# A change to a kernel

A Trainium2 kernel in raw Bass. Each change is traced through the code before it is run; then its result is given, and at the end why.

## The kernel

This version passes the check below.

~~~python
from contextlib import ExitStack
import concourse.bass as bass
from concourse import mybir
F32 = mybir.dt.float32
I32 = mybir.dt.int32
ALU = mybir.AluOpType
ACT = mybir.ActivationFunctionType
def build_tower(nc, dense, ids, tables, w_top1, b_top1, w_top2, b_top2, w_top3, w1, b1, w2, b2, out, gram_rows):
    B, DC = dense.shape
    NF = len(tables)
    K = tables[0].shape[1]
    H = w1.shape[0]
    N1, N2 = w_top1.shape[1], w_top2.shape[1]
    P = 128
    Q = P // K
    NA, NU, NT = 13, 8, 5
    NB = NU + NT
    U0, T0 = NA, NA + NU
    def n_pairs(n):
        return n * (n + 1) // 2
    PA, PB, PT = n_pairs(NA), n_pairs(NB), n_pairs(NT)
    ONE_ROW = PA
    T_ROW = PA + 1
    CUBIC_ROWS = T_ROW + PT
    ROWS = (PB, CUBIC_ROWS + NA)
    L0, L1 = 1 + NA + NU, NF
    COLS = L0 + L1
    WRAP_A, WRAP_T = NA // 2, NT // 2
    SLOT_B = NA + WRAP_A
    SLOT_T = SLOT_B + NB + NU
    SLOTS = SLOT_B + 2 * NB + WRAP_T
    SLOT_L = WRAP_A
    l_order = [(WRAP_A + i) % NA for i in range(NA)] + list(range(NA, NF))
    C_BB = 0
    C_AA = C_BB + PB
    C_B1 = C_AA + PA
    C_TT = C_B1 + 1
    C_AB = C_TT + PT
    C_TU = C_AB + NA * NB
    C_UU = C_TU + NT * NU
    RW = C_UU + NU * NU
    UB = 16
    UNITS = 4
    BT = P // Q
    HB = 256
    BLOCKS = B // HB - 1
    QUAD = 4
    GRAMS = NA * NF
    NG = -(-GRAMS // P)
    GC = -(-GRAMS // NG)
    VR = max(PB, CUBIC_ROWS)
    C1, C2 = N1 // P, N2 // P
    FILLS_T = BT // QUAD * 2
    VOFF = [(0, l_order[i]) for i in range(NA + NU)] + [(1, f) for f in l_order]
    NV = len(VOFF)
    assert K == 32 and NF == NA + NB and NA % 2 and NB % 2 and NT % 2 and H == P
    assert RW <= 512 and COLS == NV + 1 and NG == 3 and NA == NB and C_AA + VR <= RW
    with ExitStack() as ctx:
        def sb(name, shape, dt=F32):
            return ctx.enter_context(nc.sbuf_tensor(name, shape, dt))
        def sem(name):
            return ctx.enter_context(nc.semaphore(name))
        moments = sb("moments", [P, COLS * HB])
        cubic_w = sb("cubic_w", [VR, NV, H])
        pairs = sb("pairs", [P, UNITS, UB, sum(ROWS)])
        block_e = sb("block_e", [P, UNITS, UB, Q, 1 + NF])
        rows_e = sb("rows_e", [P, 2, NF * K])
        emb_t = sb("emb_t", [P, SLOTS, BT])
        late = sb("late", [P, NB * RW])
        gram_w = sb("gram_w", [GC, NG + 1, H])
        wt1 = sb("wt1", [P, 3, N1])
        wt2 = sb("wt2", [P, C1, N2])
        wt3 = sb("wt3", [P, C2])
        dense_y = sb("dense_y", [P, B])
        dense_t = dense_y[0:DC, :]
        y_all = dense_y[32:33, :]
        ids_all = sb("ids_all", [P, B // P, NF], I32)
        ids_now = sb("ids_now", [P, 2, NF], I32)
        ident = sb("ident", [P, P])
        bias1 = sb("bias1", [P, C1])
        bias2 = sb("bias2", [P, C2])
        bias_in = sb("bias_in", [P, 2])
        bias_z = sb("bias_z", [P, 2])
        ring = [ctx.enter_context(nc.psum_tensor(f"ring{i}", [P, 512], F32)) for i in range(4)]
        z_bank = [ctx.enter_context(nc.psum_tensor(f"z_bank{i}", [P, 512], F32)) for i in range(2)]
        h2_bank = [ctx.enter_context(nc.psum_tensor(f"h2_bank{i}", [P, 512], F32)) for i in range(2)]
        class Region:
            def __init__(self, base):
                self.base, self.at = base, 0
            def take(self, n):
                self.at += n
                return self.base[:, self.at - n:self.at]
            def take3(self, c, n):
                return self.take(c * n).rearrange("p (c n) -> p c n", n=n)
        pre = Region(moments)
        w1_raw = pre.take(NF * NF)
        w2_raw = pre.take(H * NF)
        w2_t = pre.take(NF * H)
        w1_sym = pre.take(RW)
        gram_w_rows = pre.take(GRAMS)
        dense_rows = pre.take3(B // P, DC)
        cin_a = pairs[:, 2:4].rearrange("p u b r -> p (u b r)")[:, 0:NA * RW]
        cin_b = late[:, 0:NB * RW]
        layers = Region(late)
        gram = layers.take3(NG, HB)
        z_sb = layers.take3(2, HB)
        h1_sb = layers.take3(C1, HB)
        h2_sb = layers.take3(C2, HB)
        def cin(f):
            return (cin_a, f * RW) if f < NA else (cin_b, (f - NA) * RW)
        pairs_flat = [pairs[:, u].rearrange("p b r -> p (b r)") for u in range(UNITS)]
        block_flat = [block_e[:, u].rearrange("p b q f -> p (b q f)") for u in range(UNITS)]
        RS = sum(ROWS)
        QS = 1 + NF
        emb = emb_t[:].rearrange("p s b -> p (s b)")
        def view(base, off, *dims):
            return bass.AP(base.tensor, base.offset + off, [list(base.ap[0])] + [list(d) for d in dims])
        ids_in = sem("ids_in")
        w1_in, w2_in, b_in, dense_in = sem("w1_in"), sem("w2_in"), sem("b_in"), sem("dense_in")
        mlp_w_in = sem("mlp_w_in")
        gathered = [sem("gathered0"), sem("gathered1")]
        gram_out, gram_in = sem("gram_out"), sem("gram_in")
        y_out = sem("y_out")
        ident0, ident_ready, ids_copied = sem("ident0"), sem("ident_ready"), sem("ids_copied")
        ids_passed = sem("ids_passed")
        slot_free = sem("slot_free")
        emb_ready = sem("emb_ready")
        unit_ready = sem("unit_ready")
        w1_sym_ready, gram_rows_ready = sem("w1_sym_ready"), sem("gram_rows_ready")
        sym_step, cin_w_ready, bias_ready = sem("sym_step"), sem("cin_w_ready"), sem("bias_ready")
        begun = sem("begun")
        ring_full = sem("ring_full")
        z_full, h2_full, y_full = sem("z_full"), sem("h2_full"), sem("y_full")
        ring_drained = sem("ring_drained")
        z_ready, h2_ready, y_ready = sem("z_ready"), sem("h2_ready"), sem("y_ready")
        n_w2t = -(-NF // 4)
        n_dense = B // 512
        n_v = -(-NV // 4)
        first_gw = n_w2t
        first_dense = first_gw + 1
        first_cin = first_dense + n_dense
        first_main = first_cin + NF
        first_v = first_main + FILLS_T
        FILLS_B = 2 * FILLS_T + C1
        assert FILLS_B % 4 == 0 and (FILLS_T + C1) % 4 == 0 and n_v % 4 == 0
        CONSTS0 = UNITS + UNITS * Q + 2
        CONSTS = CONSTS0 + 2
        UNIT_OPS = 4 + Q
        def full_block(i, before_v=False):
            return dict(fills=i * FILLS_B + (0 if before_v else n_v), units=i * 4, blocks=i, tile=i * 2, tiles=2)
        def tile_block(i):
            return dict(fills=BLOCKS * FILLS_B + n_v + i * (FILLS_T + C1), units=BLOCKS * 4 + i * 2, blocks=BLOCKS + i,
                        tile=BLOCKS * 2 + i, tiles=1)
        def dense_at(at, w):
            return slice(at, at + w) if isinstance(at, int) else bass.ds(at, w)
        N_SYM = sum(1 + 2 * (n // 2) for n in (NA, NB, NT)) + 4
        N_FIRST = sum(1 + 2 * (n // 2) for n in (NA, NB)) + NT + NB - 1
        N_SECOND = sum(2 * (n // 2) for n in (NA, NB)) + NT - 1
        def rotations(n, d):
            return [(0, n, 0)] if d == 0 else [(0, n - d, 0), (n - d, d, n)]
        block = ctx.enter_context(nc.Block())
        @block.sync
        def _(sp):
            sp.dma_start(ids_all[:], ids.rearrange("(t p) f -> p t f", p=P)).then_inc(ids_in, 16)
            sp.dma_start(w2_raw, w2.rearrange("h i l -> h (i l)")).then_inc(w2_in, 16)
            sp.dma_start(w1_raw, w1.rearrange("h i j -> h (i j)")).then_inc(w1_in, 16)
            sp.dma_start(bias_in[:, 0:1], b1.rearrange("(h a) -> h a", a=1)).then_inc(b_in, 16)
            sp.dma_start(bias_in[:, 1:2], b2.rearrange("(h a) -> h a", a=1)).then_inc(b_in, 16)
            sp.dma_start(dense_rows, dense.rearrange("(t p) c -> p t c", p=P)).then_inc(dense_in, 16)
            sp.dma_start(wt1[:, 0:2, :], w_top1[0:2 * P, :].rearrange("(c p) n -> p c n", p=P)).then_inc(mlp_w_in, 16)
            sp.dma_start(wt1[0:DC, 2, :], w_top1[2 * P:2 * P + DC, :]).then_inc(mlp_w_in, 16)
            sp.dma_start(wt2[:], w_top2.rearrange("(c p) n -> p c n", p=P)).then_inc(mlp_w_in, 16)
            with nc.allow_non_contiguous_dma(reason="small vectors onto the partitions"):
                sp.dma_start(wt3[:], w_top3.rearrange("(c p) a -> p (c a)", p=P)).then_inc(mlp_w_in, 16)
                sp.dma_start(bias1[:], b_top1.rearrange("(c p) -> p c", p=P)).then_inc(mlp_w_in, 16)
                sp.dma_start(bias2[:], b_top2.rearrange("(c p) -> p c", p=P)).then_inc(mlp_w_in, 16)
            def stack_gram(k):
                w = k["tiles"] * P
                sp.wait_ge(ring_drained, k["fills"] + first_main + k["tiles"] * FILLS_T)
                src = view(moments[CUBIC_ROWS:ROWS[1]], L0 * HB, [HB, NF], [1, w])
                sp.dma_start(gram_rows[:, :, 0:w], src).then_inc(gram_out, 16)
                sp.wait_ge(gram_out, k["blocks"] * 16 + 16)
                rows = gram_rows.rearrange("i l b -> (i l) b")
                for c in range(NG):
                    n = min(GC, GRAMS - c * GC)
                    sp.dma_start(gram[0:n, c, 0:w], rows[c * GC:c * GC + n, 0:w]).then_inc(gram_in, 16)
            with sp.Fori(0, BLOCKS) as i:
                stack_gram(full_block(i))
            for i in range(2):
                stack_gram(tile_block(i))
            sp.wait_ge(y_ready, BLOCKS + 2)
            sp.dma_start(out.rearrange("b a -> a b"), y_all).then_inc(y_out, 16)
            sp.wait_ge(y_out, 16)
        @block.gpsimd
        def _(pool):
            nc.gpsimd.memset(ident[:], 0.0).then_inc(ident0, 1)
            pool.wait_ge(ident0, 1)
            nc.gpsimd.affine_select(out=ident[:], in_=ident[:], pattern=[[-1, P]], compare_op=ALU.not_equal,
                                    fill=1.0, base=0, channel_multiplier=1).then_inc(ident_ready, 1)
            pool.sem_inc(slot_free, 2)
            pool.wait_ge(ids_in, 16)
            with pool.Fori(0, B // P // 2) as pair:
                for slot in range(2):
                    pool.wait_ge(slot_free, pair * 2 + slot + 1)
                    nc.gpsimd.tensor_copy(ids_now[:, slot, :], ids_all[:, bass.ds(pair * 2 + slot, 1), :]).then_inc(ids_copied, 1)
                    pool.wait_ge(ids_copied, pair * 2 + slot + 1)
                    pool.sem_inc(ids_passed, 1)
                    for f in range(NF):
                        nc.gpsimd.indirect_dma_start(
                            out=rows_e[:, slot, f * K:(f + 1) * K], out_offset=None, in_=tables[f],
                            in_offset=bass.IndirectOffsetOnAxis(ap=ids_now[:, slot, f:f + 1], axis=0),
                        ).then_inc(gathered[slot], 16)
        @block.vector
        def _(dve):
            def add(dst, a, b, signal):
                nc.vector.tensor_tensor(dst, a, b, ALU.add).then_inc(signal, 1)
            def copy(dst, src, signal):
                nc.vector.tensor_copy(dst, src).then_inc(signal, 1)
            def ones_row(u):
                nc.vector.memset(pairs[:, u, :, PB + ONE_ROW:PB + ONE_ROW + 1], 1.0).then_inc(unit_ready, 1)
            for u in range(UNITS):
                nc.vector.memset(block_e[:, u], 0.0).then_inc(unit_ready, 1)
            dve.wait_ge(unit_ready, UNITS)
            for u in range(UNITS):
                for q in range(Q):
                    nc.vector.memset(block_e[q * K:(q + 1) * K, u, :, q, 0:1], 1.0).then_inc(unit_ready, 1)
            for u in range(2):
                ones_row(u)
            dve.wait_ge(w1_in, 16)
            dve.wait_ge(b_in, 32)
            for at, n, f0 in ((C_BB, NB, U0), (C_AA, NA, 0), (C_TT, NT, T0)):
                copy(view(w1_sym, at, [1, n]), view(w1_raw, f0 * (NF + 1), [NF + 1, n]), w1_sym_ready)
                for d in range(1, n // 2 + 1):
                    for i, m, wrap in rotations(n, d):
                        a, b = f0 + i, f0 + i + d - wrap
                        add(view(w1_sym, at + d * n + i, [1, m]), view(w1_raw, a * NF + b, [NF + 1, m]),
                            view(w1_raw, b * NF + a, [NF + 1, m]), w1_sym_ready)
            copy(view(w1_sym, C_B1, [1, 1]), bias_in[:, 0:1], w1_sym_ready)
            add(view(w1_sym, C_AB, [NB, NA], [1, NB]), view(w1_raw, U0, [NF, NA], [1, NB]),
                view(w1_raw, U0 * NF, [1, NA], [NF, NB]), w1_sym_ready)
            add(view(w1_sym, C_TU, [NU, NT], [1, NU]), view(w1_raw, T0 * NF + U0, [NF, NT], [1, NU]),
                view(w1_raw, U0 * NF + T0, [1, NT], [NF, NU]), w1_sym_ready)
            copy(view(w1_sym, C_UU, [NU, NU], [1, NU]), view(w1_raw, U0 * NF + U0, [NF, NU], [1, NU]), w1_sym_ready)
            first = NA - WRAP_A
            copy(view(gram_w_rows, 0, [NF, NA], [1, first]), view(w1_raw, WRAP_A, [NF, NA], [1, first]), gram_rows_ready)
            copy(view(gram_w_rows, first, [NF, NA], [1, WRAP_A]), view(w1_raw, 0, [NF, NA], [1, WRAP_A]), gram_rows_ready)
            add(view(gram_w_rows, NA, [NF, NA], [1, NB]), view(w1_raw, U0, [NF, NA], [1, NB]),
                view(w1_raw, U0 * NF, [1, NA], [NF, NB]), gram_rows_ready)
            nc.vector.tensor_scalar(bias_z[:], bias_in[:], float(K), None, ALU.mult).then_inc(bias_ready, 1)
            def fold(dst, src, signal):
                add(dst, dst, src, signal)
            def cin_view(f, column, *dims):
                part, at = cin(f)
                return view(part, at + column, *dims)
            def first_pass(sig):
                for n, at, own0, l0, nl, ls, xs in ((NA, C_AA, 0, U0, NB, 1, NB), (NB, C_BB, U0, 0, NA, NB, 1)):
                    for d in range(n // 2 + 1):
                        for i, m, wrap in rotations(n, d):
                            j = i + d - wrap
                            fold(cin_view(l0, at + d * n + i, [RW, nl], [1, m]),
                                 cin_view(own0 + j, C_AB + i * xs, [ls, nl], [RW + xs, m]), sig)
                for d in range(NT):
                    fold(tu_cell(d), cin_view(T0 + d, C_TU, [1, NU], [RW + NU, NT - d]), sig)
                for e in range(1, NB):
                    u_lo, u_hi = max(0, NU - e), min(NU - 1, NB - 1 - e)
                    at = e * NB + u_lo if e <= NB // 2 else (NB - e) * NB + e + u_lo
                    m = u_hi - u_lo + 1
                    fold(cin_view(U0, C_BB + at, [RW, NU], [1, m]),
                         cin_view(U0 + e + u_lo, C_UU + u_lo, [NU, NU], [RW + 1, m]), sig)
            def tu_cell(d):
                at = d * NB + NU if d <= NB // 2 else (NB - d) * NB + NU + d
                return cin_view(U0, C_BB + at, [RW, NU], [1, NT - d])
            def second_pass(sig):
                for n, at, own0, l0, nl, ls, xs in ((NA, C_AA, 0, U0, NB, 1, NB), (NB, C_BB, U0, 0, NA, NB, 1)):
                    for d in range(1, n // 2 + 1):
                        for i, m, wrap in rotations(n, d):
                            j = i + d - wrap
                            fold(cin_view(l0, at + d * n + i, [RW, nl], [1, m]),
                                 cin_view(own0 + i, C_AB + j * xs, [ls, nl], [RW + xs, m]), sig)
                for d in range(1, NT):
                    fold(tu_cell(d), cin_view(T0, C_TU + d * NU, [1, NU], [RW + NU, NT - d]), sig)
            def tile_units(slot, gathers, made, tiles):
                dve.wait_ge(gathered[slot], gathers)
                dve.wait_ge(unit_ready, made)
                for dst, f, n, signal in ((0, 0, NA, emb_ready), (NA, 0, WRAP_A, emb_ready), (SLOT_B, U0, NB, emb_ready),
                                          (SLOT_B + NB, U0, NB, emb_ready), (SLOT_B + 2 * NB, T0, WRAP_T, slot_free)):
                    nc.vector.transpose(view(emb, dst * BT, [1, n * BT]),
                                        rows_e[:, slot, f * K:(f + n) * K]).then_inc(signal, 1)
                dve.wait_ge(emb_ready, tiles * 4 + 4)
                dve.wait_ge(slot_free, tiles + 3)
            def make_unit(u, h):
                b0 = h * UB
                pb, be = pairs_flat[u], block_flat[u]
                for at, n, s in ((0, NB, SLOT_B), (PB, NA, 0), (PB + T_ROW, NT, SLOT_T)):
                    nc.vector.tensor_tensor(
                        view(pb, at, [RS, UB], [n, n // 2 + 1], [1, n]),
                        view(emb, s * BT + b0, [1, UB], [0, n // 2 + 1], [BT, n]),
                        view(emb, s * BT + b0, [1, UB], [BT, n // 2 + 1], [BT, n]),
                        ALU.mult).then_inc(unit_ready, 1)
                copy(view(pb, PB + CUBIC_ROWS, [RS, UB], [1, NA]), view(emb, b0, [1, UB], [BT, NA]), unit_ready)
                for q in range(Q):
                    part = slice(q * K, (q + 1) * K)
                    copy(view(be[part], q * QS + 1, [Q * QS, UB], [1, NF]),
                         view(emb[part], SLOT_L * BT + b0, [1, UB], [BT, NF]), unit_ready)
            tile_units(0, 16 * NF, CONSTS0, 0)
            for h in range(2):
                make_unit(h, h)
            dve.wait_ge(ring_drained, first_cin + NF)
            first_pass(sym_step)
            dve.wait_ge(sym_step, N_FIRST)
            second_pass(cin_w_ready)
            dve.wait_ge(ring_drained, first_v + n_v)
            for u in range(2, UNITS):
                ones_row(u)
            tile_units(1, 16 * NF, CONSTS + 2 * UNIT_OPS, 1)
            for h in range(2):
                make_unit(2 + h, h)
            with dve.Fori(1, B // P // 2) as pair:
                for slot in range(2):
                    tile_units(slot, pair * (16 * NF) + 16 * NF, pair * (4 * UNIT_OPS) + CONSTS + slot * 2 * UNIT_OPS,
                               pair * 2 + slot)
                    for h in range(2):
                        u = slot * 2 + h
                        dve.wait_ge(begun, pair * 5 + u + 1)
                        make_unit(u, h)
        @block.tensor
        def _(pe):
            fill = [0]
            def ring_bank():
                n = fill[0]
                fill[0] += 1
                if n >= 4:
                    pe.wait_ge(ring_drained, n - 3)
                return ring[n % 4]
            pe.wait_ge(ident_ready, 1)
            pe.wait_ge(w2_in, 16)
            w2v = w2_raw.rearrange("h (i l) -> h i l", l=NF)
            for c in range(n_w2t):
                bank = ring_bank()
                for f in range(4 * c, min(4 * c + 4, NF)):
                    mm = nc.tensor.transpose(bank[:, (f % 4) * H:(f % 4 + 1) * H], w2v[:, :, f], ident[:])
                    if f % 4 == 0 and c < UNITS:
                        mm.then_inc(begun, 1)
                mm.then_inc(ring_full, 1)
            pe.wait_ge(gram_rows_ready, 3)
            pe.wait_ge(w1_sym_ready, N_SYM)
            bank = ring_bank()
            for c in range(NG):
                n = min(GC, GRAMS - c * GC)
                nc.tensor.transpose(bank[0:n, c * H:(c + 1) * H], gram_w_rows[:, c * GC:c * GC + n], ident[:])
            nc.tensor.transpose(bank[0:PB, NG * H:(NG + 1) * H], w1_sym[:, C_BB:C_BB + PB], ident[:]).then_inc(ring_full, 1)
            pe.wait_ge(dense_in, 16)
            for c in range(n_dense):
                bank = ring_bank()
                for t in range(4):
                    mm = nc.tensor.transpose(bank[0:DC, t * P:(t + 1) * P], dense_rows[:, c * 4 + t, :], ident[:])
                mm.then_inc(ring_full, 1)
            for f in range(NF):
                bank = ring_bank()
                nc.tensor.matmul(bank[:, 0:RW], w2_t[:, f * H:(f + 1) * H], w1_sym,
                                 start=True, stop=True).then_inc(ring_full, 1)
            def transpose_cubic():
                pe.wait_ge(cin_w_ready, N_SECOND)
                for c in range(n_v):
                    n = first_v + c
                    bank = ring[n % 4]
                    pe.wait_ge(ring_drained, n - 3)
                    for v in range(4 * c, min(4 * c + 4, NV)):
                        g, f = VOFF[v]
                        part, at = cin(f)
                        at += C_BB if g == 0 else C_AA
                        mm = nc.tensor.transpose(bank[0:VR, (v % 4) * H:(v % 4 + 1) * H], part[:, at:at + VR], ident[:])
                    mm.then_inc(ring_full, 1)
            def unit_moments(k, tile_n, u, h, consts=CONSTS):
                pe.wait_ge(unit_ready, k["units"] * UNIT_OPS + (tile_n * 2 + h + 1) * UNIT_OPS + consts)
                for quad in range(UB // QUAD):
                    for g in range(2):
                        n = first_main + tile_n * FILLS_T + h * (FILLS_T // 2) + quad * 2 + g
                        bank = ring[n % 4]
                        pe.wait_ge(ring_drained, k["fills"] + n - 3)
                        cols = L0 if g == 0 else L1
                        for b in range(quad * QUAD, (quad + 1) * QUAD):
                            at = b % QUAD * Q * cols
                            mm = nc.tensor.matmul(bank[0:ROWS[g], at:at + Q * cols],
                                                  pairs[:, u, b, 0:PB] if g == 0 else pairs[:, u, b, PB:RS],
                                                  view(block_flat[u], b * Q * QS + g, [QS, Q], [1, cols]),
                                                  start=True, stop=True)
                            if quad == g == b == 0:
                                mm.then_inc(begun, 1)
                        mm.then_inc(ring_full, 1)
            def block_layers(k):
                w = k["tiles"] * P
                moments_done = first_main + k["tiles"] * FILLS_T
                pe.wait_ge(ring_drained, k["fills"] + moments_done)
                for v in range(NV):
                    g, f = VOFF[v]
                    rows = PB if g == 0 else (CUBIC_ROWS if f >= T0 else T_ROW)
                    mm = nc.tensor.matmul(z_bank[1][:, 0:w], cubic_w[0:rows, v, :], moments[0:rows, (v + 1) * HB:(v + 1) * HB + w],
                                          start=(v == 0), stop=(v == NV - 1))
                    if v == 0:
                        mm.then_inc(begun, 1)
                mm.then_inc(z_full, 1)
                nc.tensor.matmul(z_bank[0][:, 0:w], gram_w[0:PB, NG, :], moments[0:PB, 0:w], start=True, stop=False)
                pe.wait_ge(gram_in, k["blocks"] * (16 * NG) + 16 * NG)
                for c in range(NG):
                    rows = min(GC, GRAMS - c * GC)
                    mm = nc.tensor.matmul(z_bank[0][:, 0:w], gram_w[0:rows, c, :], gram[0:rows, c, 0:w],
                                          start=False, stop=(c == NG - 1))
                mm.then_inc(z_full, 1)
                for part in range(3):
                    if part:
                        pe.wait_ge(z_ready, k["blocks"] * 2 + part)
                    for m in range(C1):
                        bank = ring[(moments_done + m) % 4]
                        cols = slice(m * P, (m + 1) * P)
                        if part == 0:
                            lhs, rhs = wt1[0:DC, 2, cols], dense_t[:, dense_at(k["tile"] * P, w)]
                        else:
                            lhs, rhs = wt1[:, 2 - part, cols], z_sb[:, 2 - part, 0:w]
                        mm = nc.tensor.matmul(bank[:, 0:w], lhs, rhs, start=(part == 0), stop=(part == 2))
                        if part == 2:
                            mm.then_inc(ring_full, 1)
                for c in range(C1):
                    pe.wait_ge(ring_drained, k["fills"] + moments_done + c + 1)
                    for m in range(C2):
                        mm = nc.tensor.matmul(h2_bank[m][:, 0:w], wt2[:, c, m * P:(m + 1) * P], h1_sb[:, c, 0:w],
                                              start=(c == 0), stop=(c == C1 - 1))
                        if c == C1 - 1:
                            mm.then_inc(h2_full, 1)
                for c in range(C2):
                    pe.wait_ge(h2_ready, k["blocks"] * C2 + c + 1)
                    mm = nc.tensor.matmul(z_bank[1][32:33, 0:w], wt3[:, c:c + 1], h2_sb[:, c, 0:w],
                                          start=(c == 0), stop=(c == C2 - 1))
                mm.then_inc(y_full, 1)
            pe.wait_ge(mlp_w_in, 16 * 6)
            k = full_block(0, before_v=True)
            for h in range(2):
                unit_moments(k, 0, h, h, CONSTS0)
            transpose_cubic()
            k = full_block(0)
            for h in range(2):
                unit_moments(k, 1, 2 + h, h)
            block_layers(k)
            with pe.Fori(1, BLOCKS) as i:
                k = full_block(i)
                for tile in range(2):
                    for h in range(2):
                        unit_moments(k, tile, tile * 2 + h, h)
                block_layers(k)
            for i in range(2):
                k = tile_block(i)
                for h in range(2):
                    unit_moments(k, 0, i * 2 + h, h)
                block_layers(k)
        @block.scalar
        def _(act):
            def drain(n, dst, rows, cols):
                act.wait_ge(ring_full, n + 1)
                nc.scalar.activation(dst, ring[n % 4][0:rows, 0:cols], ACT.Copy).then_inc(ring_drained, 1)
            n = 0
            for c in range(n_w2t):
                w = min(4, NF - 4 * c) * H
                drain(n, w2_t[:, 4 * c * H:4 * c * H + w], P, w)
                n += 1
            act.wait_ge(ring_full, n + 1)
            for c in range(NG):
                rows = min(GC, GRAMS - c * GC)
                nc.scalar.activation(gram_w[0:rows, c, :], ring[n % 4][0:rows, c * H:(c + 1) * H], ACT.Copy)
            nc.scalar.activation(gram_w[0:PB, NG, :], ring[n % 4][0:PB, NG * H:(NG + 1) * H], ACT.Copy).then_inc(ring_drained, 1)
            n += 1
            for c in range(n_dense):
                drain(n, dense_t[:, c * 512:(c + 1) * 512], DC, 512)
                n += 1
            for f in range(NF):
                part, at = cin(f)
                drain(n, part[:, at:at + RW], P, RW)
                n += 1
            def tile_moments(k, tile_n):
                for h in range(2):
                    for quad in range(UB // QUAD):
                        for g in range(2):
                            n = first_main + tile_n * FILLS_T + h * (FILLS_T // 2) + quad * 2 + g
                            cols, rows = (L0, L1)[g], ROWS[g]
                            act.wait_ge(ring_full, k["fills"] + n + 1)
                            dst = view(moments[0:rows], g * L0 * HB + tile_n * P + h * UB + quad * QUAD, [BT, Q], [HB, cols], [1, QUAD])
                            src = view(ring[n % 4][0:rows, :], 0, [cols, Q], [1, cols], [Q * cols, QUAD])
                            nc.scalar.activation(dst, src, ACT.Copy).then_inc(ring_drained, 1)
            def block_layers(k):
                w = k["tiles"] * P
                moments_done = first_main + k["tiles"] * FILLS_T
                for c in (1, 0):
                    act.wait_ge(z_full, k["blocks"] * 2 + 2 - c)
                    nc.scalar.activation(z_sb[:, c, 0:w], z_bank[c][:, 0:w], ACT.Identity,
                                         bias=bias_z[:, c:c + 1]).then_inc(z_ready, 1)
                for m in range(C1):
                    n = moments_done + m
                    act.wait_ge(ring_full, k["fills"] + n + 1)
                    nc.scalar.activation(h1_sb[:, m, 0:w], ring[n % 4][:, 0:w], ACT.Relu,
                                         bias=bias1[:, m:m + 1]).then_inc(ring_drained, 1)
                for m in range(C2):
                    act.wait_ge(h2_full, k["blocks"] * C2 + m + 1)
                    nc.scalar.activation(h2_sb[:, m, 0:w], h2_bank[m][:, 0:w], ACT.Relu,
                                         bias=bias2[:, m:m + 1]).then_inc(h2_ready, 1)
                act.wait_ge(y_full, k["blocks"] + 1)
                nc.scalar.activation(y_all[:, dense_at(k["tile"] * P, w)], z_bank[1][32:33, 0:w], ACT.Copy).then_inc(y_ready, 1)
            act.wait_ge(bias_ready, 1)
            act.wait_ge(mlp_w_in, 16 * 6)
            tile_moments(full_block(0, before_v=True), 0)
            cw = cubic_w[:].rearrange("p v h -> p (v h)")
            for c in range(n_v):
                w = min(4, NV - 4 * c) * H
                drain(first_v + c, cw[:, 4 * c * H:4 * c * H + w], VR, w)
            k = full_block(0)
            tile_moments(k, 1)
            block_layers(k)
            with act.Fori(1, BLOCKS) as i:
                k = full_block(i)
                for tile in range(2):
                    tile_moments(k, tile)
                block_layers(k)
            for i in range(2):
                k = tile_block(i)
                tile_moments(k, 0)
                block_layers(k)
_TABLES = [f"tbl_{f}" for f in range(26)]
_INS = ["dense_ctx", "ids"] + _TABLES + ["W_top1", "b_top1", "W_top2", "b_top2", "W_top3",
                                         "L0_rec_W1", "L0_rec_b1", "L0_rec_W2", "L0_rec_b2"]
def kernel(**inputs):
    import numpy as _np
    import concourse.bacc as _bacc
    from concourse import mybir as _mybir
    from concourse.bass_utils import run_bass_kernel_spmd as _run
    nc = _bacc.Bacc("TRN2", target_bir_lowering=False, num_devices=1)
    arrays, aps = {}, {}
    for name in _INS:
        a = _np.ascontiguousarray(inputs[name])
        arrays[f"in_{name}_dram"] = a
        aps[name] = nc.dram_tensor(f"in_{name}_dram", a.shape, _mybir.dt.from_np(a.dtype), kind="ExternalInput").ap()
    out = nc.dram_tensor("out_0_dram", (inputs["dense_ctx"].shape[0], 1), _mybir.dt.float32, kind="ExternalOutput").ap()
    gram_rows = nc.dram_tensor("gram_rows", (13, 26, 256), _mybir.dt.float32, kind="Internal").ap()
    build_tower(nc, aps["dense_ctx"], aps["ids"], [aps[t] for t in _TABLES], aps["W_top1"], aps["b_top1"],
                aps["W_top2"], aps["b_top2"], aps["W_top3"], aps["L0_rec_W1"], aps["L0_rec_b1"],
                aps["L0_rec_W2"], aps["L0_rec_b2"], out, gram_rows)
    r = _run(nc, [arrays], core_ids=[0])
    return r.results[0]["out_0_dram"]
~~~

## The check

Each version is built for the chip and then run in the instruction-level simulator with its race detector on. The run must end, and the outputs must be finite and agree with the reference within bounds. A version can fail by a data race, a semaphore race, a deadlock, NaN or inf, wrong values, a read of memory that it has not written, or a refusal by the build. The simulator fills memory that was never written with NaN and refuses most reads of bytes that still belong to an earlier tile.

## Change 1, to the kernel above

~~~diff
--- before.py
+++ after.py
@@ -43,7 +43,7 @@
     UNITS = 4
     BT = P // Q
     HB = 256
-    BLOCKS = B // HB - 1
+    LAST = B // HB
     QUAD = 4
     GRAMS = NA * NF
     NG = -(-GRAMS // P)
@@ -141,18 +141,25 @@
         first_cin = first_dense + n_dense
         first_main = first_cin + NF
         first_v = first_main + FILLS_T
+        FILLS_U = FILLS_T // 2
         FILLS_B = 2 * FILLS_T + C1
-        assert FILLS_B % 4 == 0 and (FILLS_T + C1) % 4 == 0 and n_v % 4 == 0
+        assert first_main % 4 == 0 and FILLS_U % 4 == 0 and FILLS_B % 4 == 0 and n_v % 4 == 0
         CONSTS0 = UNITS + UNITS * Q + 2
         CONSTS = CONSTS0 + 2
         UNIT_OPS = 4 + Q
-        def full_block(i, before_v=False):
-            return dict(fills=i * FILLS_B + (0 if before_v else n_v), units=i * 4, blocks=i, tile=i * 2, tiles=2)
-        def tile_block(i):
-            return dict(fills=BLOCKS * FILLS_B + n_v + i * (FILLS_T + C1), units=BLOCKS * 4 + i * 2, blocks=BLOCKS + i,
-                        tile=BLOCKS * 2 + i, tiles=1)
-        def dense_at(at, w):
-            return slice(at, at + w) if isinstance(at, int) else bass.ds(at, w)
+        def start(k):
+            return first_main if is_first(k) else k * FILLS_B + (first_main + FILLS_T + n_v - FILLS_B)
+        def is_first(k):
+            return isinstance(k, int) and k == 0
+        def tiles(k):
+            return 1 if isinstance(k, int) and k in (0, LAST) else 2
+        def end(k):
+            return start(k) + (FILLS_T + n_v if is_first(k) else tiles(k) * FILLS_T + C1)
+        def layer1_fill(k):
+            return end(k) if isinstance(k, int) and k == LAST else start(k + 1) + FILLS_U
+        def batch_rows(k):
+            at, w = (0 if is_first(k) else k * HB - P), tiles(k) * P
+            return slice(at, at + w) if isinstance(k, int) else bass.ds(at, w)
         N_SYM = sum(1 + 2 * (n // 2) for n in (NA, NB, NT)) + 4
         N_FIRST = sum(1 + 2 * (n // 2) for n in (NA, NB)) + NT + NB - 1
         N_SECOND = sum(2 * (n // 2) for n in (NA, NB)) + NT - 1
@@ -175,20 +182,20 @@
                 sp.dma_start(bias1[:], b_top1.rearrange("(c p) -> p c", p=P)).then_inc(mlp_w_in, 16)
                 sp.dma_start(bias2[:], b_top2.rearrange("(c p) -> p c", p=P)).then_inc(mlp_w_in, 16)
             def stack_gram(k):
-                w = k["tiles"] * P
-                sp.wait_ge(ring_drained, k["fills"] + first_main + k["tiles"] * FILLS_T)
+                w = tiles(k) * P
+                sp.wait_ge(ring_drained, end(k))
                 src = view(moments[CUBIC_ROWS:ROWS[1]], L0 * HB, [HB, NF], [1, w])
                 sp.dma_start(gram_rows[:, :, 0:w], src).then_inc(gram_out, 16)
-                sp.wait_ge(gram_out, k["blocks"] * 16 + 16)
+                sp.wait_ge(gram_out, k * 16 + 16)
                 rows = gram_rows.rearrange("i l b -> (i l) b")
                 for c in range(NG):
                     n = min(GC, GRAMS - c * GC)
                     sp.dma_start(gram[0:n, c, 0:w], rows[c * GC:c * GC + n, 0:w]).then_inc(gram_in, 16)
-            with sp.Fori(0, BLOCKS) as i:
-                stack_gram(full_block(i))
-            for i in range(2):
-                stack_gram(tile_block(i))
-            sp.wait_ge(y_ready, BLOCKS + 2)
+            stack_gram(0)
+            with sp.Fori(1, LAST) as k:
+                stack_gram(k)
+            stack_gram(LAST)
+            sp.wait_ge(y_ready, LAST + 1)
             sp.dma_start(out.rearrange("b a -> a b"), y_all).then_inc(y_out, 16)
             sp.wait_ge(y_out, 16)
         @block.gpsimd
@@ -321,7 +328,7 @@
                                pair * 2 + slot)
                     for h in range(2):
                         u = slot * 2 + h
-                        dve.wait_ge(begun, pair * 5 + u + 1)
+                        dve.wait_ge(begun, pair * 5 - 3 + u + slot)
                         make_unit(u, h)
         @block.tensor
         def _(pe):
@@ -339,8 +346,6 @@
                 bank = ring_bank()
                 for f in range(4 * c, min(4 * c + 4, NF)):
                     mm = nc.tensor.transpose(bank[:, (f % 4) * H:(f % 4 + 1) * H], w2v[:, :, f], ident[:])
-                    if f % 4 == 0 and c < UNITS:
-                        mm.then_inc(begun, 1)
                 mm.then_inc(ring_full, 1)
             pe.wait_ge(gram_rows_ready, 3)
             pe.wait_ge(w1_sym_ready, N_SYM)
@@ -371,27 +376,25 @@
                         at += C_BB if g == 0 else C_AA
                         mm = nc.tensor.transpose(bank[0:VR, (v % 4) * H:(v % 4 + 1) * H], part[:, at:at + VR], ident[:])
                     mm.then_inc(ring_full, 1)
-            def unit_moments(k, tile_n, u, h, consts=CONSTS):
-                pe.wait_ge(unit_ready, k["units"] * UNIT_OPS + (tile_n * 2 + h + 1) * UNIT_OPS + consts)
-                for quad in range(UB // QUAD):
-                    for g in range(2):
-                        n = first_main + tile_n * FILLS_T + h * (FILLS_T // 2) + quad * 2 + g
-                        bank = ring[n % 4]
-                        pe.wait_ge(ring_drained, k["fills"] + n - 3)
-                        cols = L0 if g == 0 else L1
-                        for b in range(quad * QUAD, (quad + 1) * QUAD):
-                            at = b % QUAD * Q * cols
-                            mm = nc.tensor.matmul(bank[0:ROWS[g], at:at + Q * cols],
-                                                  pairs[:, u, b, 0:PB] if g == 0 else pairs[:, u, b, PB:RS],
-                                                  view(block_flat[u], b * Q * QS + g, [QS, Q], [1, cols]),
-                                                  start=True, stop=True)
-                            if quad == g == b == 0:
-                                mm.then_inc(begun, 1)
-                        mm.then_inc(ring_full, 1)
-            def block_layers(k):
-                w = k["tiles"] * P
-                moments_done = first_main + k["tiles"] * FILLS_T
-                pe.wait_ge(ring_drained, k["fills"] + moments_done)
+            def unit_moments(at, off, made, u):
+                pe.wait_ge(unit_ready, made)
+                for n in range(off, off + FILLS_U):
+                    quad, g = (n - off) // 2, n % 2
+                    bank = ring[n % 4]
+                    pe.wait_ge(ring_drained, at + (n - 3))
+                    cols = L0 if g == 0 else L1
+                    for b in range(quad * QUAD, (quad + 1) * QUAD):
+                        to = b % QUAD * Q * cols
+                        mm = nc.tensor.matmul(bank[0:ROWS[g], to:to + Q * cols],
+                                              pairs[:, u, b, 0:PB] if g == 0 else pairs[:, u, b, PB:RS],
+                                              view(block_flat[u], b * Q * QS + g, [QS, Q], [1, cols]),
+                                              start=True, stop=True)
+                        if n == off and b == 0:
+                            mm.then_inc(begun, 1)
+                    mm.then_inc(ring_full, 1)
+            def sums(k):
+                w = tiles(k) * P
+                pe.wait_ge(ring_drained, end(k))
                 for v in range(NV):
                     g, f = VOFF[v]
                     rows = PB if g == 0 else (CUBIC_ROWS if f >= T0 else T_ROW)
@@ -401,57 +404,67 @@
                         mm.then_inc(begun, 1)
                 mm.then_inc(z_full, 1)
                 nc.tensor.matmul(z_bank[0][:, 0:w], gram_w[0:PB, NG, :], moments[0:PB, 0:w], start=True, stop=False)
-                pe.wait_ge(gram_in, k["blocks"] * (16 * NG) + 16 * NG)
+                pe.wait_ge(gram_in, k * (16 * NG) + 16 * NG)
                 for c in range(NG):
                     rows = min(GC, GRAMS - c * GC)
                     mm = nc.tensor.matmul(z_bank[0][:, 0:w], gram_w[0:rows, c, :], gram[0:rows, c, 0:w],
                                           start=False, stop=(c == NG - 1))
                 mm.then_inc(z_full, 1)
+            def layer1(k):
+                w = tiles(k) * P
                 for part in range(3):
-                    if part:
-                        pe.wait_ge(z_ready, k["blocks"] * 2 + part)
+                    if part != 1:
+                        pe.wait_ge(z_ready, k * 2 + (1 if part == 0 else 2))
                     for m in range(C1):
-                        bank = ring[(moments_done + m) % 4]
                         cols = slice(m * P, (m + 1) * P)
                         if part == 0:
-                            lhs, rhs = wt1[0:DC, 2, cols], dense_t[:, dense_at(k["tile"] * P, w)]
+                            pe.wait_ge(ring_drained, layer1_fill(k) + (m - 3))
+                        if part == 1:
+                            lhs, rhs = wt1[0:DC, 2, cols], dense_t[:, batch_rows(k)]
                         else:
-                            lhs, rhs = wt1[:, 2 - part, cols], z_sb[:, 2 - part, 0:w]
-                        mm = nc.tensor.matmul(bank[:, 0:w], lhs, rhs, start=(part == 0), stop=(part == 2))
+                            lhs, rhs = wt1[:, 1 - part // 2, cols], z_sb[:, 1 - part // 2, 0:w]
+                        mm = nc.tensor.matmul(ring[m][:, 0:w], lhs, rhs, start=(part == 0), stop=(part == 2))
                         if part == 2:
                             mm.then_inc(ring_full, 1)
+            def layer2(k):
+                w = tiles(k) * P
                 for c in range(C1):
-                    pe.wait_ge(ring_drained, k["fills"] + moments_done + c + 1)
+                    pe.wait_ge(ring_drained, layer1_fill(k) + (c + 1))
                     for m in range(C2):
                         mm = nc.tensor.matmul(h2_bank[m][:, 0:w], wt2[:, c, m * P:(m + 1) * P], h1_sb[:, c, 0:w],
                                               start=(c == 0), stop=(c == C1 - 1))
                         if c == C1 - 1:
                             mm.then_inc(h2_full, 1)
+            def layer3(k):
+                w = tiles(k) * P
                 for c in range(C2):
-                    pe.wait_ge(h2_ready, k["blocks"] * C2 + c + 1)
-                    mm = nc.tensor.matmul(z_bank[1][32:33, 0:w], wt3[:, c:c + 1], h2_sb[:, c, 0:w],
+                    pe.wait_ge(h2_ready, k * C2 + C2)
+                    mm = nc.tensor.matmul(h2_bank[0][32:33, 0:w], wt3[:, c:c + 1], h2_sb[:, c, 0:w],
                                           start=(c == 0), stop=(c == C2 - 1))
                 mm.then_inc(y_full, 1)
+            def moments_and_layers(k):
+                prev = k - 1
+                for j in range(tiles(k) * 2):
+                    made = k * (4 * UNIT_OPS) + (CONSTS + (j - 1) * UNIT_OPS)
+                    unit_moments(start(k), j * FILLS_U + (C1 if j else 0), made, (j + 2) % UNITS)
+                    if j == 0:
+                        layer1(prev)
+                    if j == 1:
+                        layer2(prev)
+                layer3(prev)
+                sums(k)
             pe.wait_ge(mlp_w_in, 16 * 6)
-            k = full_block(0, before_v=True)
-            for h in range(2):
-                unit_moments(k, 0, h, h, CONSTS0)
+            for j in range(2):
+                unit_moments(start(0), j * FILLS_U, CONSTS0 + (j + 1) * UNIT_OPS, j)
             transpose_cubic()
-            k = full_block(0)
-            for h in range(2):
-                unit_moments(k, 1, 2 + h, h)
-            block_layers(k)
-            with pe.Fori(1, BLOCKS) as i:
-                k = full_block(i)
-                for tile in range(2):
-                    for h in range(2):
-                        unit_moments(k, tile, tile * 2 + h, h)
-                block_layers(k)
-            for i in range(2):
-                k = tile_block(i)
-                for h in range(2):
-                    unit_moments(k, 0, i * 2 + h, h)
-                block_layers(k)
+            sums(0)
+            moments_and_layers(1)
+            with pe.Fori(2, LAST) as k:
+                moments_and_layers(k)
+            moments_and_layers(LAST)
+            layer1(LAST)
+            layer2(LAST)
+            layer3(LAST)
         @block.scalar
         def _(act):
             def drain(n, dst, rows, cols):
@@ -475,53 +488,62 @@
                 part, at = cin(f)
                 drain(n, part[:, at:at + RW], P, RW)
                 n += 1
-            def tile_moments(k, tile_n):
-                for h in range(2):
-                    for quad in range(UB // QUAD):
-                        for g in range(2):
-                            n = first_main + tile_n * FILLS_T + h * (FILLS_T // 2) + quad * 2 + g
-                            cols, rows = (L0, L1)[g], ROWS[g]
-                            act.wait_ge(ring_full, k["fills"] + n + 1)
-                            dst = view(moments[0:rows], g * L0 * HB + tile_n * P + h * UB + quad * QUAD, [BT, Q], [HB, cols], [1, QUAD])
-                            src = view(ring[n % 4][0:rows, :], 0, [cols, Q], [1, cols], [Q * cols, QUAD])
-                            nc.scalar.activation(dst, src, ACT.Copy).then_inc(ring_drained, 1)
-            def block_layers(k):
-                w = k["tiles"] * P
-                moments_done = first_main + k["tiles"] * FILLS_T
+            def unit_moments(at, off, tile_n, h):
+                for n in range(off, off + FILLS_U):
+                    quad, g = (n - off) // 2, n % 2
+                    cols, rows = (L0, L1)[g], ROWS[g]
+                    act.wait_ge(ring_full, at + (n + 1))
+                    dst = view(moments[0:rows], g * L0 * HB + tile_n * P + h * UB + quad * QUAD, [BT, Q], [HB, cols], [1, QUAD])
+                    src = view(ring[n % 4][0:rows, :], 0, [cols, Q], [1, cols], [Q * cols, QUAD])
+                    nc.scalar.activation(dst, src, ACT.Copy).then_inc(ring_drained, 1)
+            def sums(k):
+                w = tiles(k) * P
                 for c in (1, 0):
-                    act.wait_ge(z_full, k["blocks"] * 2 + 2 - c)
+                    act.wait_ge(z_full, k * 2 + (2 - c))
                     nc.scalar.activation(z_sb[:, c, 0:w], z_bank[c][:, 0:w], ACT.Identity,
                                          bias=bias_z[:, c:c + 1]).then_inc(z_ready, 1)
+            def layer1(k):
+                w = tiles(k) * P
                 for m in range(C1):
-                    n = moments_done + m
-                    act.wait_ge(ring_full, k["fills"] + n + 1)
-                    nc.scalar.activation(h1_sb[:, m, 0:w], ring[n % 4][:, 0:w], ACT.Relu,
+                    act.wait_ge(ring_full, layer1_fill(k) + (m + 1))
+                    nc.scalar.activation(h1_sb[:, m, 0:w], ring[m][:, 0:w], ACT.Relu,
                                          bias=bias1[:, m:m + 1]).then_inc(ring_drained, 1)
+            def layer2(k):
+                w = tiles(k) * P
                 for m in range(C2):
-                    act.wait_ge(h2_full, k["blocks"] * C2 + m + 1)
+                    act.wait_ge(h2_full, k * C2 + (m + 1))
                     nc.scalar.activation(h2_sb[:, m, 0:w], h2_bank[m][:, 0:w], ACT.Relu,
                                          bias=bias2[:, m:m + 1]).then_inc(h2_ready, 1)
-                act.wait_ge(y_full, k["blocks"] + 1)
-                nc.scalar.activation(y_all[:, dense_at(k["tile"] * P, w)], z_bank[1][32:33, 0:w], ACT.Copy).then_inc(y_ready, 1)
+            def layer3(k):
+                act.wait_ge(y_full, k + 1)
+                nc.scalar.activation(y_all[:, batch_rows(k)], h2_bank[0][32:33, 0:tiles(k) * P],
+                                     ACT.Copy).then_inc(y_ready, 1)
+            def moments_and_layers(k):
+                prev = k - 1
+                for j in range(tiles(k) * 2):
+                    unit_moments(start(k), j * FILLS_U + (C1 if j else 0), j // 2, j % 2)
+                    if j == 0:
+                        layer1(prev)
+                    if j == 1:
+                        layer2(prev)
+                layer3(prev)
+                sums(k)
             act.wait_ge(bias_ready, 1)
             act.wait_ge(mlp_w_in, 16 * 6)
-            tile_moments(full_block(0, before_v=True), 0)
+            for j in range(2):
+                unit_moments(start(0), j * FILLS_U, 0, j)
             cw = cubic_w[:].rearrange("p v h -> p (v h)")
             for c in range(n_v):
                 w = min(4, NV - 4 * c) * H
                 drain(first_v + c, cw[:, 4 * c * H:4 * c * H + w], VR, w)
-            k = full_block(0)
-            tile_moments(k, 1)
-            block_layers(k)
-            with act.Fori(1, BLOCKS) as i:
-                k = full_block(i)
-                for tile in range(2):
-                    tile_moments(k, tile)
-                block_layers(k)
-            for i in range(2):
-                k = tile_block(i)
-                tile_moments(k, 0)
-                block_layers(k)
+            sums(0)
+            moments_and_layers(1)
+            with act.Fori(2, LAST) as k:
+                moments_and_layers(k)
+            moments_and_layers(LAST)
+            layer1(LAST)
+            layer2(LAST)
+            layer3(LAST)
 _TABLES = [f"tbl_{f}" for f in range(26)]
 _INS = ["dense_ctx", "ids"] + _TABLES + ["W_top1", "b_top1", "W_top2", "b_top2", "W_top3",
                                          "L0_rec_W1", "L0_rec_b1", "L0_rec_W2", "L0_rec_b2"]
~~~

### Trace

1. Hunks in order.
- `BLOCKS` becomes `LAST = B // HB`. Helpers `start`, `end`, `tiles`, `layer1_fill`, `batch_rows` replace the dicts, and the assertion gains `first_main % 4` and `FILLS_U % 4`.
- SP: `stack_gram` runs over k = 0..LAST, and the last wait becomes `y_ready >= LAST + 1`.
- DVE: the `begun` threshold becomes `pair * 5 - 3 + u + slot`.
- PE: the four early `begun` increments go. `block_layers` is split into `sums`, `layer1`, `layer2`, `layer3`; `moments_and_layers(k)` runs `layer1(prev)` and `layer2(prev)` after its first and second units, then `layer3(prev)` and `sums(k)` after its last unit. The layer-1 banks become `ring[m]`, its part order becomes z1, dense, z0, and y moves from `z_bank[1]` to `h2_bank[0]` row 32.
- ACT: the same split and order.

2. Sizes. NA = NB = 13, NU = 8, NT = 5; PB = 91, CUBIC_ROWS = 107, RW = 471, FILLS_T = 16, FILLS_U = 8, NV = 47, n_v = 12, UNIT_OPS = 8. `FILLS_B = 32 + C1` must divide by 4; C1 = 4 is taken, since four ring banks hold the layer-1 outputs. B is not printed.

3. Does the new assertion refuse the build? first_main = 7 + 1 + B/512 + 26, so B/512 must be 2 mod 4. With N1 = 512 and N2 = 256, the B-independent SBUF tiles come to 49152 + 24064 + 54016 + 27648 + 6656 + 6016 + 24492 + 2048 + 6144 + 4096 + about 780 = about 205,100 bytes per partition. `dense_y` and `ids_all` add 4.81 B bytes. The Trainium skill's SBUF page gives about 208 KiB usable, 212,992 bytes, so B = 2048 could not have fitted. B = 1024 gives first_main = 36 and satisfies the assertion, though 1536 would not. B = 1024 fits the power-of-two shapes and is used below; a little doubt stays. LAST = 4.

4. Fill numbering. start(0) = 36. Units occupy 36..51 and cubic transposes 52..63, so end(0) = 64. start(k) = 36k + 28 gives 64, 100, 136, 172, and end(k) = start + 36 for k = 1..3, each meeting the next start. end(4) = 172 + 16 + 4 = 192. In block 1, j = 0 uses 64..71, layer1(0) uses layer1_fill(0) = 72..75, and j = 1 uses 76..83. In block 4: 172..179, layer1(3) at 180..183, 184..191, then layer1(4) at 192..195. Every start is a multiple of 4 and the layer-1 offset is 8, so `ring[m]` and `ring[n % 4]` name the proper bank. `off` is even, so `g = n % 2` starts at 0.

5. Can PE overwrite an undrained ring bank? Fill n waits for n - 3 drains: fill 72 waits 69, fill 76 waits `at + 9` = 73, which is the drain of fill 72. The layer-1 wait sits in part 0, before the first write. PE and ACT list fills in the same order, and `ring_full` is raised only by PE's transposes and matmuls and `ring_drained` only by ACT's activations, so neither has ambiguous increments. Closed.

6. Units. DVE counts 22 constants, 16 for units 0 and 1, 2 for `ones_row`, then 8 per unit. Block k, piece j is unit g = 2 + 4(k-1) + j, ready at 24 + 8(g+1) = 32k + 24 + 8(j-1), exactly `made`. Block 1: 48, 56, 64, 72. Block 4, j = 1: 152 = 24 + 16·8. Slot g % 4 is `(j + 2) % UNITS`. ACT's `j // 2`, `j % 2` match the tile and half.

7. Does the lower `begun` threshold release a unit slot early? PE's sequence: unit0 1, unit1 2, sums0 3, units 2..5 4..7, sums1 8, units 6..9 9..12, sums2 13, units 10..13 14..17, sums3 18, then 19, 20, 21. DVE at pair 1 waits 2, 3, 5, 6. These are the first increments after units 0, 1, 2, 3. Pair 2 waits 7, 8, 10, 11 after units 4..7 (6, 7, 9, 10). Pair 3 waits 12, 13, 15, 16 after units 8..11 (11, 12, 14, 15). The Trainium skill's TensorE page says matmuls complete in program order, so each increment proves the old unit was read. The highest needed event never needs the unit being made: unit 7 waits for unit 4, and unit 9 waits for sums1, which needs units up to 5. No cycle here.

8. Moments and gram. Could ACT start block k + 1 moments while the SP DMA or PE reads block k? ACT runs `sums(k)` first and waits `z_full >= 2k + 2`. PE raises that after `gram_in >= 48k + 48`, behind both `gram_out` and all moments matmuls. Then `stack_gram(k+1)` waits `ring_drained >= end(k+1)`, past that point, before reusing `gram_rows` and `gram`. At k = 0 the threshold 64 also covers the cubic transposes that read `cin_b`, which `gram` and `z_sb` alias.

9. z_sb. `sums(k)` on ACT overwrites it after `z_full` of block k, which PE issues behind `layer1(k-1)`. Part 0 takes slot 1 after z_ready 2k + 1, ACT's first (`for c in (1, 0)`), and part 2 takes slot 0 after 2k + 2. The dense part opens no group. Weights `wt1[:, 1]`, `wt1[:, 0]` agree with it.

10. h1 and h2. ACT's `layer1(k+1)` writes `h1_sb` after ring_full from PE `layer1(k+1)`, later than PE `layer2(k)`. ACT's `layer2(k+1)` writes `h2_sb` after `h2_full`, later than PE `layer3(k)`. Both are ordered.

11. Moved y. PE writes `h2_bank[0][32:33]` while ACT might still read that bank. The wait `h2_ready >= k*C2 + C2` is met only when both ACT reads are done; start=True clears bits of a quadrant whose sums have been used. Then could `layer2(k+1)` write the bank under ACT's y read? It waits `ring_drained >= layer1_fill(k+1) + 1`, a drain ACT issues after `layer3(k)`, and the ACT queue is strict FIFO. PE's intervening `sums(k+1)` uses z_banks only, last read in ACT `sums(k)`, before the drains up to end(k+1). This was the likeliest bank conflict and it is closed.

12. Columns and ends. `batch_rows` gives 0..127, 128..383, 384..639, 640..895, 896..1023, matching tiles 1, 2, 2, 2, 1. Inside `Fori(2, 4)` prev is 1 or 2, so two tiles and a dynamic start of 128 or 384 are right; prev = 0 and 3 are plain integers. y_ready reaches 5 = LAST + 1. z_full, h2_full and y_full totals are 10, 10, 5. Tail layers wait 196 drains at most, all produced.

13. Deadlock across PE, ACT and SP: PE layer1(k-1) needs ACT sums(k-1), which precedes ACT's first drain of block k, and PE has only queued ring fills ahead. PE layer3 needs ACT layer2, which needs only PE layer2, earlier on PE. `sums(k)` needs SP's gram, which needs drains already due. No loop.

14. Weighing: the riskiest new access is y in `h2_bank[0]`, closed by `h2_ready` before and `ring_drained` after. The remaining doubt is the unprinted B against the new assertion, and symbolic expressions with a subtracted constant. The forecast is a pass.

Verdict before the run: it passes the check (chance of passing: 88 in 100).

### Result

The version passed the check.

## Why change 1 passed

A near version failed with a data race:

~~~text
RaceCondition: Single-core race (core 0)
WRITE(late) without proper synchronization with prior op WRITE(late) which is DVE instruction #83, but this WRITE is only synchronized with DVE instructions through #82. The current op is SDMA packets on HWDGE queue of SP (qSPDynamicHW) engines 0 (#13 on engine 0).
Prior Instruction I-390 : DVE TensorTensor wait:S[ring_drained]>=36 out=[dt.float32@late_set+91:[[6123, 128], [471, 13], [1, 13]]] in=[dt.float32@late_set+91:[[6123, 128], [471, 13], [1, 13]], dt.float32@pairs_set+6950:[[13504, 128], [1, 13], [484, 13]]] op=AluOpType.add  update:S[sym_step]++1
[cut]
~~~

From that version to this one:

~~~diff
--- before.py
+++ after.py
@@ -155,5 +155,5 @@
             return 1 if isinstance(k, int) and k in (0, LAST) else 2
         def end(k):
-            return start(k) + (FILLS_T if is_first(k) else tiles(k) * FILLS_T + C1)
+            return start(k) + (FILLS_T + n_v if is_first(k) else tiles(k) * FILLS_T + C1)
         def layer1_fill(k):
             return end(k) if isinstance(k, int) and k == LAST else start(k + 1) + FILLS_U
@@ -414,13 +414,14 @@
                 w = tiles(k) * P
                 for part in range(3):
-                    if part:
-                        pe.wait_ge(z_ready, k * 2 + part)
+                    if part != 1:
+                        pe.wait_ge(z_ready, k * 2 + (1 if part == 0 else 2))
                     for m in range(C1):
                         cols = slice(m * P, (m + 1) * P)
                         if part == 0:
                             pe.wait_ge(ring_drained, layer1_fill(k) + (m - 3))
+                        if part == 1:
                             lhs, rhs = wt1[0:DC, 2, cols], dense_t[:, batch_rows(k)]
                         else:
-                            lhs, rhs = wt1[:, 2 - part, cols], z_sb[:, 2 - part, 0:w]
+                            lhs, rhs = wt1[:, 1 - part // 2, cols], z_sb[:, 1 - part // 2, 0:w]
                         mm = nc.tensor.matmul(ring[m][:, 0:w], lhs, rhs, start=(part == 0), stop=(part == 2))
                         if part == 2:
~~~

The easiest break was SP's first gram stacking. `gram` is carved from `late`, and so is `cin_b`, which DVE folds and PE's `transpose_cubic()` reads. The line that protects it is `return start(k) + (FILLS_T + n_v if is_first(k) else tiles(k) * FILLS_T + C1)`: `end(0)` is 36 + 16 + 12 = 64, so `sp.wait_ge(ring_drained, end(k))` cannot pass before all twelve cubic drains. Those follow PE's transposes, which wait `cin_w_ready >= N_SECOND`. The second DVE pass in turn waits for the first.

The near version left `n_v` out, giving 52, met by the block-0 moment drains alone. These prove that units 0 and 1 were made, but nothing about the folds. The message names exactly that pair. I-390 waits `ring_drained` >= 36 and adds 13 by 13 elements at `late` offset 91 = `C_AA`; its input at `pairs` 6950 is 6752 + `C_AB` 198. It is the first fold of `first_pass`. The other party is an SP queue DMA into `late`, likely the first `gram` load.

The rule comes from the message and code: a DMA write over another engine's earlier write needs a wait that covers the earlier writer. The other hunk reorders the layer-1 parts and their `z_ready` waits; it does not touch this order.

The trace in hindsight. The forecast was right. Step 8 decided it: "the threshold 64 also covers the cubic transposes". Step 4 supplied end(0) = 64. 

Step 3 inferred B = 1024 from space and the new assertion; the near message's wait at 36 equals `first_cin + NF`, which settles `first_main` = 36 and B/512 = 2. Step 2 took C1 = 4 on unprinted shapes; `FILLS_B % 4` and the four `ring` banks force it. The pass settles the doubt over subtracted constants in symbolic expressions for this build and simulator. How the moved y write behaves on a chip is not run.

To carry over. When wait thresholds are folded into one helper for a special first block, check that its value still covers every phase whose buffers the waiter overwrites, here the `n_v` cubic drains before SP writes `gram` over `cin_b`.
